# Two transformer layers with attention, routed experts and a dense MLP

A Trainium2 kernel in raw Bass, and a series of changes to it. Each change is traced through the code, then its result is given.

Each engine runs its own program over 1024 tokens in eight tiles of 128, and named semaphores order the engines; one PSUM tensor `bank` of eight banks carries every TensorE product. Per layer, TensorE transposes normalized rows, forms queries, keys and values, runs attention over twelve heads and projects the result, while ScalarE evacuates banks and computes exponentials, square roots and Gelu, and VectorE adds, subtracts and normalizes. `gates_by_halves` then interleaves transposes, gate scores and the `positions` counts, and `output_bias` adds the combined expert biases. `experts` loops over the row tiles of each expert with `Fori`, using high and low halves of weights and activations: hidden products use banks 0 to 2, row transposes banks 3 to 5, and outputs banks 6 and 7. In the second layer a dense `mlp` runs before routing.

## The inputs

The reference program's inputs, by name, type and shape:

~~~text
x: float32 [1, 32, 32, 384]
L0_conv_qkv_w: float32 [1152, 384]
L0_conv_qkv_b: float32 [1152]
L0_conv_proj_w: float32 [384, 384]
L0_conv_proj_b: float32 [384]
L0_ffn_gate_w: float32 [8, 384]
L0_ffn_gate_b: float32 [8]
L0_ffn_w_fc: float32 [8, 1536, 384]
L0_ffn_b_fc: float32 [8, 1536]
L0_ffn_w_proj: float32 [8, 384, 1536]
L0_ffn_b_proj: float32 [8, 384]
L1_conv_wq: float32 [384, 384]
L1_conv_bq: float32 [384]
L1_conv_wk: float32 [384, 384]
L1_conv_bk: float32 [384]
L1_conv_wv: float32 [384, 384]
L1_conv_bv: float32 [384]
L1_conv_wo: float32 [384, 384]
L1_conv_bo: float32 [384]
L1_conv_attn_biases: float32 [12, 2]
L1_conv_ln1_g: float32 [384]
L1_conv_ln1_b: float32 [384]
L1_conv_ln3_g: float32 [384]
L1_conv_ln3_b: float32 [384]
L1_conv_w1: float32 [384, 1536]
L1_conv_b1: float32 [1536]
L1_conv_w2: float32 [1536, 384]
L1_conv_b2: float32 [384]
L1_ffn_gate_w: float32 [384, 6]
L1_ffn_gate_b: float32 [6]
L1_ffn_w1: float32 [6, 384, 1536]
L1_ffn_b1: float32 [6, 1536]
L1_ffn_w2: float32 [6, 1536, 384]
L1_ffn_b2: float32 [6, 384]
~~~

## The kernel

This version passes the check below. Parts that the changes do not touch are left out, as marked.

~~~python
from contextlib import ExitStack
from itertools import groupby
import numpy as np
import concourse.bass as bass
from concourse import mybir
F32 = mybir.dt.float32
F32R = mybir.dt.float32r
BF16 = mybir.dt.bfloat16
U32 = mybir.dt.uint32
I32 = mybir.dt.int32
ALU = mybir.AluOpType
ACT = mybir.ActivationFunctionType
AX = mybir.AxisListType
P = 128
T = 1024
C = 384
META = 4
W = C + META
F = 1536
NT = T // P
NC_ = C // P
NF = F // P
H = 12
D = C // H
HPC = P // D
SCALE = float(D) ** -0.5
HALF = 512
NH = T // HALF
S = 32
V = P // S
ROPE = 8
E0, E1 = 8, 6
EM = 8
TOP = 2
WIDE = 384
NB = WIDE // P
RANK_N = ((320, 256, 320, 320, 256, 256, 256, 256), (384, 256, 384, 384, 320, 320))
NARROW = 256
TILES = EM + TOP * T // NARROW
MOST = T // NARROW
ROWS = TILES + MOST + 2
REGION = T + NARROW
SLOTS = EM * REGION + WIDE
HALVES = 2
TH = NT // HALVES
QT = T // NARROW
CLEARS = 4
H_RING = 3
HELD = 4 * C
QUARTER = 256
NQ = T // QUARTER
HEADS = (0, 4, 8, 1, 2, 3, 5, 6, 7, 9, 10, 11)
DONE_AT = (5, 8, 11)
POOL_HEADS = 2
ROW_DMAS = 4 * (HPC - 1) - (POOL_HEADS - 1)
GROUP = 4
NG = NF // GROUP
ROW_MAX = 96
XN_RING = 4
P_RING = 4
PAIR_RING = 2
PART = T // HPC
EVACS = 2 * HPC
PAIRS = H * NT // 2 - 1
LEAD = 13
NEG = 2
def build(nc, a, out):
    with ExitStack() as ctx:
        program(nc, a, out, ctx)
# ... lines 70 to 78 left out
def maxima_at(u):
    return 1 + (u % NT == 0)
# ... lines 81 to 86 left out
ALONE_FROM = alone_from()
def scores_at(u):
    return 0 if u >= ALONE_FROM and (u - ALONE_FROM) % 2 else 4
def program(nc, a, out, ctx):
    def sb(name, shape, dt=F32, where=ctx):
        return where.enter_context(nc.sbuf_tensor(name, shape, dt))
    def sem(name):
        return ctx.enter_context(nc.semaphore(name))
    grouped = [nc.dram_tensor(f"grouped{n}", (SLOTS, W), F32, kind="Internal").ap() for n in range(2)]
    residual = [nc.dram_tensor("residual0", (T + P, C), F32, kind="Internal").ap(), out]
    LN_PE = {0: 0, 1: NT, 3: 2 * NT, 4: 3 * NT, 5: 4 * NT}
    BY_HALVES = (1, 4, 5)
    ROOTS = {k: sum(2 if j in BY_HALVES else 1 for j in range(k)) for k in range(6)}
    XN = {0: 0, 1: NT, 3: 2 * NT, 4: 3 * NT, 5: 4 * NT}
# ... lines 101 to 117 left out
    def h_tile(f, n_own):
        at = f % (HELD // n_own) * n_own
        return held[:, at:at + n_own]
# ... lines 121 to 213 left out
    bank = ctx.enter_context(nc.psum_tensor("bank", [P, 8, HALF], F32))
    G = {}
    def named(name):
        if name not in G:
            G[name] = sem(name)
        return G[name]
    EACH = {"qk_mm": NT, "qk": NT, "qk_tr": NT, "hi": NT, "lo": NT, "v_mm": NT, "v": NT,
# ... lines 221 to 224 left out
    def since(n, name, value):
        return named(name), n * EACH[name] + value
# ... lines 227 to 230 left out
        def load(name, dst, src):
            sp.dma_start(dst, src).then_inc(named(name), 16)
            loads[name] = loads.get(name, 0) + 16
        def attention_weights(n, pre):
            load(f"{pre}w", w_qkv[:, :, :], a[f"{pre}qkv"].rearrange("(c p) n -> p c n", p=P))
            load(f"{pre}w", b_qkv[:, :], a[f"{pre}bqkv"].partition_broadcast(P))
            load(f"{pre}bias_o", b_o[:, :], a[f"{pre}bo"].partition_broadcast(P))
# ... lines 238 to 317 left out
    TABLES = 8
    CONST = 16 * 5
    FFC = [32, 64, 80]
# ... lines 321 to 323 left out
        def step(ins):
            n[0] += 1
            ins.then_inc(done, 1)
            pool.wait_ge(done, n[0])
# ... lines 328 to 359 left out
    def tables(pool):
# ... lines 361 to 367 left out
        pool.iota(tile_no[:, :], pattern=[[1, ROWS]], base=0, channel_multiplier=0,
                  allow_small_or_imprecise_dtypes=True).then_inc(done, 1)
        pool.memset(rows[:, 0, :], 0.0).then_inc(done, 1)
        pool.wait_ge(done, 6)
        pool.iota(row_token[:, 0:1], pattern=[[0, 1]], base=T, channel_multiplier=1,
                  allow_small_or_imprecise_dtypes=True).then_inc(done, 1)
        rank_tables(pool)
        pool.iota(lanes[:, :], pattern=[[1, EM]], base=0, channel_multiplier=0,
                  allow_small_or_imprecise_dtypes=True).then_inc(done, 1)
        pool.wait_ge(done, TABLES)
    def runs(of):
# ... lines 379 to 383 left out
    def rank_tables(pool):
        done, n = named("ranked"), 0
        for k in range(2):
            pool.iota(ranked[:, k, 0, 1:EM], pattern=[[-1, EM - 1]], base=EM - 2, channel_multiplier=0,
                      allow_small_or_imprecise_dtypes=True).then_inc(done, 1)
            pool.memset(ranked[:, k, 0, 0:1], 2.0e6).then_inc(done, 1)
            n += 2
# ... lines 391 to 404 left out
    def exchange(pool, n, pre, n_e):
# ... lines 406 to 416 left out
        PUT = 16
# ... lines 418 to 493 left out
    def _(pool):
        pool.memset(ident[:, :], 0.0).then_inc(named("id0"), 1)
        pool.wait_ge(named("id0"), 1)
        pool.affine_select(out=ident[:, :], in_=ident[:, :], compare_op=ALU.not_equal, fill=1.0, base=0,
                           pattern=[[-1, P]], channel_multiplier=1).then_inc(named("ident"), 1)
        pool.wait_ge(named("ident"), 1)
        tables(pool)
        for n, pre in enumerate(("l0", "l1")):
# ... lines 502 to 528 left out
            else:
                pool.wait_ge(named("cleared"), 16 * 2 * CLEARS)
                pool.iota(row_token, pattern=[[P, NT]], base=0, channel_multiplier=1,
                          allow_small_or_imprecise_dtypes=True).then_inc(named("row_token"), 1)
                pool.wait_ge(*since(n, "proj_add", NT))
                pool.memset(nothing[:, :, :], 0.0).then_inc(named("h_zero"), 1)
# ... lines 535 to 540 left out
    def _(dve):
# ... lines 542 to 546 left out
        def stats(src, t):
            step(dve.bn_stats(bn_raw[:, t, :], src[:, t, :]))
            dve.bn_aggr(bn_mv[:, t, :], bn_raw[:, t, :]).then_inc(named("stats"), 1)
# ... lines 550 to 586 left out
        def qkv(n, pre):
            dve.wait_ge(named(f"{pre}w"), 32)
            if n:
                dve.wait_ge(named("l1trig"), 16)
            for t in range(NT + 1):
                if t < NT:
                    b = 3 * (t % 2)
                    dve.wait_ge(*since(n, "qk_mm", t + 1))
                    if t:
                        dve.wait_ge(*since(n, "qk_tr", t))
                    for i in range(2):
                        ins = dve.tensor_tensor(qk_tok[:, C * i:C * i + C], bank[:, b + i, 0:C],
                                                b_qkv[:, C * i:C * i + C], ALU.add)
                    if n:
                        step(ins)
                        ins = rope(t)
                    ins.then_inc(named("qk"), 1)
                if t:
                    u = t - 1
                    dve.wait_ge(*since(n, "hi", u + 1))
                    if u % 2 == 0 and u >= 4:
                        dve.wait_ge(named(f"{pre}first{u // 2 % 2}"), 16 * 3 * (u // 4))
                        dve.wait_ge(named(f"{pre}stack{u // 2 % 2}"), 16 * ROW_DMAS * (u // 4))
                    for i in range(2):
                        tok = slice(P * (u % 2), P * (u % 2) + P)
                        ins = dve.tensor_tensor(stage[:, u // 2 % 2, 2 * i + 1, :, tok],
                                                bank[:, 6 + i, 0:C].rearrange("p (c q) -> p c q", c=NC_),
                                                stage[:, u // 2 % 2, 2 * i, :, tok].bitcast(F32), ALU.subtract)
                    ins.then_inc(named("lo"), 1)
                if t < NT:
                    dve.wait_ge(*since(n, "v_mm", t + 1))
                    dve.tensor_tensor(v_tok[:, t, :], bank[:, b + 2, 0:C], b_qkv[:, 2 * C:3 * C],
                                      ALU.add).then_inc(named("v"), 1)
# ... lines 620 to 634 left out
        def attention(n, pre):
            order = maxima_order()
            at = [0]
            def maxima(count):
                for _ in range(count):
                    if at[0] == len(order):
                        return
                    kind, h, t = order[at[0]]
                    dve.wait_ge(*since(n, "mx_mm", at[0] + 1))
                    pair = 2 * (at[0] % 2)
                    if kind == "tile":
# ... lines 646 to 774 left out
        def output_bias(k):
# ... lines 776 to 787 left out
            dve.wait_ge(named("b2_add"), NT * (k + 1))
        def high_weights(pre, index):
            dve.wait_ge(named(f"{pre}w1_in"), 16 * index + 16)
            for i in range(NG):
                own = slice(F // NG * i, F // NG * (i + 1))
                dve.tensor_copy(w1_hi[:, :, own], w1[:, :, own]).then_inc(named(f"{pre}w1_hi"), 1)
                low_weights(pre, index, False, i)
# ... lines 795 to 806 left out
        def experts(k, pre, n_e):
            def rows_low(g):
                for b in range(NB):
                    own = slice(b * P, b * P + P)
                    dve.wait_ge(named(f"{pre}x_hi"), NB * g + (b + 1))
                    dve.tensor_tensor(xt_lo[:, :, own], bank[:, 3 + b, 0:C].rearrange("p (c q) -> p c q", c=NC_),
                                      xt_hi[:, :, own].bitcast(F32), ALU.subtract).then_inc(named(f"{pre}x_lo"), 1)
            rows_low(0)
            low_weights(pre, k, True)
            dve.wait_ge(named("plan"), k + 1)
            for r in range(n_e):
                n_tiles = dve.value_load(plan[0:1, 0, r:r + 1], min_val=1, max_val=MOST)
                first = dve.value_load(plan[0:1, 1, r:r + 1], min_val=0, max_val=TILES)
                first_block = dve.value_load(plan[0:1, 2, r:r + 1], min_val=0, max_val=TILES * NB)
                with dve.Fori(0, n_tiles) as i:
                    rows_low(first + i + 1)
                if r + 1 < n_e:
                    high_weights(pre, k + r + 1)
                    for i in range(NG):
                        if i < NG - 1:
                            dve.wait_ge(named(f"{pre}w2_free{i}"), first + n_tiles)
                        else:
                            dve.wait_ge(named(f"{pre}y_mm"), first_block + n_tiles * -(-RANK_N[k][r] // P))
                        if i == 0:
                            dve.wait_ge(named(f"{pre}w2_in"), 16 * (k + r + 1) + 16)
                        own = slice(GROUP * i, GROUP * i + GROUP)
                        dve.tensor_copy(w2_hi[:, own, :], w2[:, own, :]).then_inc(named(f"{pre}w2_hi"), 1)
                        low_weights(pre, k + r + 1, True, i)
# ... lines 835 to 838 left out
        def mlp(normalize_half):
# ... lines 840 to 846 left out
            for q in range(QT):
                for f in range(NF):
                    at = NF * q + f
                    dve.wait_ge(named("hT_hi"), at + 1)
                    dve.tensor_tensor(h_lo[:, f, 0:NARROW], h_tile(f, NARROW),
                                      h_hi[:, f, 0:NARROW].bitcast(F32), ALU.subtract).then_inc(named("hT_low"), 1)
# ... lines 853 to 875 left out
        attention(0, "l0")
        project(0, "l0", x_res, lambda half: normalize(1, x_res, 1e-5, flat, half))
        route(0, "l0", E0)
        take_back()
        normalize_twice(1e-6, 1e-5)
        qkv(1, "l1")
        attention(1, "l1")
        project(1, "l1", flat, lambda half: normalize(4, flat, 1e-5, None, half))
        mlp(lambda half: normalize(5, x_res, 1e-5, flat, half))
        route(1, "l1", E1)
    @block.scalar
    def _(act):
        preloads = [0]
        def root(k, half=None):
            of = slice(0, NT) if half is None else slice(half * NT // 2, (half + 1) * NT // 2)
            act.wait_ge(named("var"), ROOTS[k] + (half or 0) + 1)
            act.activation(std[:, of], var_eps[:, of], ACT.Sqrt).then_inc(named("std"), 1)
        def to_xT(k, aff=None, between=None, then=None):
            if aff is not None:
                act.wait_ge(named("const"), CONST)
            if k in BY_HALVES:
                root(k, 0)
            if between is not None:
                between()
            for t in range(NT):
                if k in BY_HALVES and t == 2:
                    root(k, 1)
                    if then is not None:
                        preload(then)
                act.wait_ge(named("ln_tr"), LN_PE[k] + t + 1)
                tok = slice(t * P, (t + 1) * P)
                if aff is None:
                    ins = act.activation(xT[:, :, tok], bank[:, t % 4, 0:C].rearrange("p (c q) -> p c q", c=NC_),
                                         ACT.Copy)
                else:
                    for c in range(NC_):
                        ins = act.activation(xT[:, c, tok], bank[:, t % 4, c * P:(c + 1) * P], ACT.Identity,
                                             scale=affine[:, aff, 0, c:c + 1], bias=affine[:, aff, 1, c:c + 1])
                ins.then_inc(named("xT"), 1)
        def high_halves(n, pre):
            for t in range(NT):
                act.wait_ge(*since(n, "qk_tr", t + 1))
                if t % 2 == 0 and t >= 4:
                    act.wait_ge(named(f"{pre}first{t // 2 % 2}"), 16 * 3 * (t // 4))
                    act.wait_ge(named(f"{pre}stack{t // 2 % 2}"), 16 * ROW_DMAS * (t // 4))
                    act.wait_ge(*since(n, "act_rows", 2 * (t - 2)))
                    act.wait_ge(*since(n, "pool_rows", 2 * (t - 2)))
                for i in range(2):
                    ins = act.activation(stage[:, t // 2 % 2, 2 * i, :, P * (t % 2):P * (t % 2) + P],
                                         bank[:, 6 + i, 0:C].rearrange("p (c q) -> p c q", c=NC_), ACT.Copy)
                ins.then_inc(named("hi"), 1)
                act.wait_ge(*since(n, "hi", t + 1))
                for j in range(HPC):
                    for stack, kind in ((q_stack, 0), (k_stack, 2)):
                        ins = act.activation(stack[0:D, j:H:HPC, t * P:(t + 1) * P],
                                             stage[D * j:D * j + D, t // 2 % 2, kind, :,
                                                   P * (t % 2):P * (t % 2) + P].bitcast(F32), ACT.Copy)
                    if j in (0, HPC - 1):
                        ins.then_inc(named("act_rows"), 1)
        def softmax(n, pre):
            def keep(h, i):
                part, sums = divmod(i, 2)
                c, j = divmod(HEADS[h], HPC)
                to = den if sums else attT
                act.activation(to[D * j:D * j + D, c, part * PART:part * PART + PART],
                               bank[D * part:D * part + D, 6 + h % 2, sums * PART:sums * PART + PART],
                               ACT.Copy).then_inc(named("acc_copy"), 1)
            act.wait_ge(*since(n, "v_mm", NT))
            for u in range(H * NT):
                h, kt = divmod(u, NT)
                act.wait_ge(*since(n, "st", u + 1))
                if u >= P_RING:
                    act.wait_ge(*since(n, "pv", u - P_RING + 1))
                    act.wait_ge(*since(n, "pair", min((u - P_RING) // 2 + 1, PAIRS)))
                b = scores_at(u)
                act.activation(probs[:, u % P_RING, :], bank[:, b:b + 2, :].rearrange("p a b -> p (a b)"), ACT.Exp,
                               scale=SCALE).then_inc(named("exp"), 1)
                if h and 3 <= kt < 7:
                    act.wait_ge(*since(n, "pv", NT * h))
                    act.wait_ge(*since(n, "den_mm", NT // 2 * h))
                    keep(h - 1, 2 * (kt - 3))
                    keep(h - 1, 2 * (kt - 3) + 1)
            act.wait_ge(*since(n, "pv", NT * H))
            act.wait_ge(*since(n, "den_mm", PAIRS))
            for i in range(EVACS):
                keep(H - 1, i)
        def preload(func):
            act.activation(idle[:, :], ident[0:1, 0:1], func).then_inc(named("preload"), 1)
            preloads[0] += 1
            act.wait_ge(named("preload"), preloads[0])
        def high_weights(pre, index, second):
            for i in range(NG):
                if i == 0:
                    act.wait_ge(named(f"{pre}w2_in" if second else f"{pre}w1_in"), 16 * index + 16)
                if second:
                    own = slice(GROUP * i, GROUP * i + GROUP)
                    act.activation(w2_hi[:, own, :], w2[:, own, :], ACT.Copy).then_inc(named(f"{pre}w2_hi"), 1)
                else:
                    own = slice(F // NG * i, F // NG * (i + 1))
                    act.activation(w1_hi[:, :, own], w1[:, :, own], ACT.Copy).then_inc(named(f"{pre}w1_hi"), 1)
        def mlp_gelu():
            act.wait_ge(named("ffc"), FFC[1])
            for q in range(QT):
                for f in range(NF):
                    at = NF * q + f
                    act.wait_ge(named("ff_h"), at + 1)
                    if at >= HELD // NARROW:
                        act.wait_ge(named("hT_low"), at - HELD // NARROW + 1)
                    act.activation(h_tile(f, NARROW), bank[:, f % H_RING, 0:NARROW], ACT.Gelu,
                                   bias=b1[:, E0 + E1, f:f + 1]).then_inc(named("ff_g"), 1)
                    act.wait_ge(named("ff_g"), at + 1)
                    act.activation(h_hi[:, f, 0:NARROW], h_tile(f, NARROW),
                                   ACT.Copy).then_inc(named("hT_hi"), 1)
        def experts(k, pre, n_e, func, row):
            def rows_high(g):
                for b in range(NB):
                    own = slice(b * P, b * P + P)
                    act.wait_ge(named(f"{pre}x_tr"), NB * g + (b + 1))
                    act.activation(xt_hi[:, :, own], bank[:, 3 + b, 0:C].rearrange("p (c q) -> p c q", c=NC_),
                                   ACT.Copy).then_inc(named(f"{pre}x_hi"), 1)
            def gelus(g, n_own, lane):
                for f in range(NF):
                    act.wait_ge(named(f"{pre}h"), g * NF + (f + 1))
                    if f >= HELD // n_own:
                        act.wait_ge(named(f"{pre}h_lo"), g * NF + (f - HELD // n_own + 1))
                    act.activation(h_tile(f, n_own), bank[:, f % H_RING, 0:n_own], func,
                                   bias=b1[:, bass.ds(lane + row, 1), f]).then_inc(named(f"{pre}g"), 1)
                    act.wait_ge(named(f"{pre}g"), g * NF + (f + 1))
                    act.activation(h_hi[:, f, 0:n_own], h_tile(f, n_own),
                                   ACT.Copy).then_inc(named(f"{pre}h_hi"), 1)
            preload(func)
            rows_high(0)
            act.wait_ge(named("plan"), k + 1)
            for r in range(n_e):
                n_own = RANK_N[k][r]
                blocks = -(-n_own // P)
                n_tiles = act.value_load(plan[0:1, 0, r:r + 1], min_val=1, max_val=MOST)
                first = act.value_load(plan[0:1, 1, r:r + 1], min_val=0, max_val=TILES)
                first_block = act.value_load(plan[0:1, 2, r:r + 1], min_val=0, max_val=TILES * NB)
                lane = act.value_load(plan[0:1, 3, r:r + 1], min_val=0, max_val=n_e - 1)
                with act.Fori(0, n_tiles) as i:
                    g = first + i
                    gb = first_block + i * blocks
                    gelus(g, n_own, lane)
                    rows_high(g + 1)
                    act.wait_ge(named(f"{pre}whose"), 5 * g + 5)
                    act.wait_ge(named(f"{pre}y_out"), gb * 16 + 16)
                    for b in range(blocks):
                        own = min(P, n_own - b * P)
                        act.wait_ge(named(f"{pre}y_mm"), gb + (b + 1))
                        act.activation(y_tile[0:own, b, :], bank[0:own, 6 + b % 2, 0:C], ACT.Copy,
                                       scale=gate[0:own, b:b + 1]).then_inc(named(f"{pre}y_sb"), 1)
        def gap(k):
            for half in range(HALVES):
                of = slice(TH * half, TH * half + TH)
                act.wait_ge(named("gap"), HALVES * k + half + 1)
                act.activation(gates[:, 1, of], gates[:, 0, of], ACT.Exp).then_inc(named("gap_exp"), 1)
        root(0)
        to_xT(0)
        high_halves(0, "l0")
        softmax(0, "l0")
        high_weights("l0", 0, False)
        to_xT(1, then=ACT.Exp)
        gap(0)
        high_weights("l0", 0, True)
        experts(0, "l0", E0, ACT.Gelu_apprx_tanh, 0)
        root(2)
        root(3)
        to_xT(3, 0)
        high_halves(1, "l1")
        softmax(1, "l1")
        high_weights("l1", 0, False)
        to_xT(4, 1, then=ACT.Gelu)
        high_weights("l1", 0, True)
        mlp_gelu()
        to_xT(5, between=lambda: high_weights("l1", 1, False), then=ACT.Exp)
        gap(1)
        high_weights("l1", 1, True)
        experts(1, "l1", E1, ACT.Gelu, E0)
    @block.tensor
    def _(pe):
        def transposes(k, after=None):
            pe.wait_ge(named("ident"), 1)
            for t in range(NT):
                if t < 4 and after is not None:
                    after(t)
                turn(k, t)
            pe.wait_ge(named("xT"), LN_PE[k] + NT)
        def turn(k, t):
            pe.wait_ge(named("xn"), XN[k] + t + 1)
            if t >= 4:
                pe.wait_ge(named("xT"), LN_PE[k] + t - 3)
            tile = flat[:, t, :] if k in (1, 5) else xn[:, t % XN_RING, :]
            for c in range(NC_):
                ins = pe.transpose(bank[:, t % 4, c * P:(c + 1) * P], tile[:, c * P:(c + 1) * P], ident[:, :])
            ins.then_inc(named("ln_tr"), 1)
        def gate_scores(n, k, n_e, t):
            pe.wait_ge(named("xT"), LN_PE[k] + t + 1)
            if t == 0:
                pe.wait_ge(named("const"), CONST)
            at = t % TH * EM
            for c in range(NC_):
                ins = pe.matmul(bank[:, 4 + t // TH, at:at + n_e], xT[:, c, t * P:(t + 1) * P], w_gate[:, n, c, 0:n_e],
                                start=(c == 0), stop=(c == NC_ - 1))
            ins.then_inc(named("gate_mm"), 1)
        def positions(n, half):
            pe.wait_ge(named("routed"), HALVES * n + half + 1)
            to = bank[:, 6 + half, 0:TH * EM].rearrange("p (t e) -> p t e", t=TH)
            for i in range(TH):
                t = TH * half + i
                ins = pe.matmul(to[:, i, :], tri[:, :], routed[:, t, :], start=True, stop=(t == 0))
                for was in range(t):
                    ins = pe.matmul(to[:, i, :], ones_b[:, :], routed[:, was, :], start=False, stop=(was == t - 1))
            if half == HALVES - 1:
                for t in range(NT):
                    ins = pe.matmul(bank[:, 7, TH * EM:TH * EM + EM], ones_b[:, :], routed[:, t, :],
                                    start=(t == 0), stop=(t == NT - 1))
            ins.then_inc(named("counted"), 1)
        def gates_by_halves(n, k, n_e, after):
            for t in range(NT):
                if t < 4:
                    after(t)
                turn(k, t)
                if t:
                    gate_scores(n, k, n_e, t - 1)
                if t == NT - 2:
                    positions(n, 0)
            gate_scores(n, k, n_e, NT - 1)
            positions(n, 1)
        def qkv(n, pre):
            pe.wait_ge(named(f"{pre}w"), 32)
            def product(t, i):
                for c in range(NC_):
                    ins = pe.matmul(bank[:, 3 * (t % 2) + i, 0:C], xT[:, c, t * P:(t + 1) * P],
                                    w_qkv[:, c, C * i:C * i + C], start=(c == 0), stop=(c == NC_ - 1))
                return ins
            for t in range(NT + 1):
                if t < NT:
                    if t >= 2:
                        pe.wait_ge(*since(n, "v", t - 1))
                    product(t, 0)
                    product(t, 1).then_inc(named("qk_mm"), 1)
                if t:
                    u = t - 1
                    pe.wait_ge(*since(n, "qk", u + 1))
                    if u:
                        pe.wait_ge(*since(n, "lo", u))
                    for i in range(2):
                        for c in range(NC_):
                            ins = pe.transpose(bank[:, 6 + i, c * P:(c + 1) * P],
                                               qk_tok[:, C * i + c * P:C * i + c * P + P], ident[:, :])
                    ins.then_inc(named("qk_tr"), 1)
                if t < NT:
                    product(t, 2).then_inc(named("v_mm"), 1)
            pe.wait_ge(*since(n, "lo", NT))
            pe.wait_ge(*since(n, "v", NT))
        def attention(n, pre):
            order = maxima_order()
            at = [0]
            for i in range(2):
                pe.wait_ge(named(f"{pre}first{i}"), 16 * 3 * NQ // 2)
# ... lines 1137 to 1139 left out
            if n:
                pe.wait_ge(named("bias_of"), H)
            def maxima(count):
                for _ in range(count):
                    if at[0] == len(order):
                        return
                    kind, h, t = order[at[0]]
                    if at[0] >= 2:
                        was, h2, t2 = order[at[0] - 2]
                        if was == "tile":
                            pe.wait_ge(*since(n, "mx_read", NT * h2 + t2 + 1))
                        else:
                            pe.wait_ge(*since(n, "shift", h2 + 1))
                    pair = 2 * (at[0] % 2)
                    tok = slice(t * P, (t + 1) * P)
                    head = HEADS[h]
                    if kind == "tile":
                        if h == NC_ and t == 0:
                            for i in range(2):
                                pe.wait_ge(named(f"{pre}stack{i}"), 16 * ROW_DMAS * NQ // 2)
# ... lines 1160 to 1162 left out
                        for half in range(NH):
                            diag = n and half == own
                            ins = pe.matmul(bank[:, pair + half, :], q_stack[0:ROW_MAX, head, tok],
                                            k_stack[0:ROW_MAX, head, half * HALF:half * HALF + HALF],
                                            start=True, stop=not diag)
                            if diag:
                                o = t * P - own * HALF
                                ins = pe.matmul(bank[:, pair + half, o:o + P], bias_of[:, head, :], key_of[:, :],
                                                start=False, stop=True)
                    else:
                        pe.wait_ge(*since(n, "neg", h + 1))
                        ins = pe.transpose(bank[0:NT, pair, 0:P], neg_max[:, h, :], ident[:, :])
                    ins.then_inc(named("mx_mm"), 1)
                    at[0] += 1
            def values(u):
                h, kt = divmod(u, NT)
                pe.wait_ge(*since(n, "exp", u + 1))
                if kt == 0 and h >= 2:
                    pe.wait_ge(*since(n, "acc_copy", EVACS * (h - 1)))
                head = HEADS[h]
                for j in range(HPC):
                    ins = pe.matmul(bank[D * j:D * j + D, 6 + h % 2, 0:PART], v_tok[:, kt, D * head:D * head + D],
                                    probs[:, u % P_RING, PART * j:PART * j + PART],
                                    start=(kt == 0), stop=(kt == NT - 1), skip_group_check=True)
                if u >= 2 * PAIRS:
                    for j in range(HPC):
                        ins = pe.matmul(bank[D * j:D * j + D, 6 + h % 2, PART:2 * PART], ones_v[:, :],
                                        probs[:, u % P_RING, PART * j:PART * j + PART],
                                        start=False, stop=(kt == NT - 1), skip_group_check=True)
                ins.then_inc(named("pv"), 1)
            def denominators(g):
                h, i = divmod(g, NT // 2)
                pe.wait_ge(*since(n, "pair", g + 1))
                for j in range(HPC):
                    ins = pe.matmul(bank[D * j:D * j + D, 6 + h % 2, PART:2 * PART], ones_v[:, :],
                                    pairs[:, g % PAIR_RING, PART * j:PART * j + PART],
                                    start=False, stop=(i == NT // 2 - 1), skip_group_check=True)
                ins.then_inc(named("den_mm"), 1)
            maxima(LEAD)
            def transposed_scores(u):
# ... lines 1203 to 1209 left out
                b = scores_at(u)
                if u and scores_at(u - 1) == b:
                    pe.wait_ge(*since(n, "exp", u))
                elif u:
                    pe.wait_ge(*since(n, "exp", u - 1))
                own = kt // (HALF // P)
                for half in range(NH):
                    diag = n and half == own
                    ins = pe.matmul(bank[:, b + half, :], k_stack[0:ROW_MAX + 1, head, kt * P:(kt + 1) * P],
                                    q_stack[0:ROW_MAX + 1, head, half * HALF:half * HALF + HALF],
                                    start=True, stop=not diag)
                    if diag:
                        o = kt * P - own * HALF
                        ins = pe.matmul(bank[:, b + half, o:o + P], key_of[:, :], bias_of[:, head, :],
                                        start=False, stop=True)
                ins.then_inc(named("st"), 1)
            for u in range(0, H * NT, 2):
# ... lines 1227 to 1231 left out
                    values(u - 1)
                if u >= 4:
                    denominators(u // 2 - 2)
            values(H * NT - 2)
            denominators(PAIRS - 1)
            values(H * NT - 1)
        def project(n, pre):
            pe.wait_ge(named("w_o"), 16 * (n + 1))
            pe.wait_ge(*since(n, "exp", H * NT))
            for t in range(NT):
                pe.wait_ge(*since(n, "att", NT * (NC_ - 1) + t + 1))
                if t >= 4:
                    pe.wait_ge(*since(n, "proj_add", t - 3))
                for c in range(NC_):
                    ins = pe.matmul(bank[:, t % 4, 0:C], attT[:, c, t * P:(t + 1) * P], w_o[:, c, :],
                                    start=(c == 0), stop=(c == NC_ - 1))
                ins.then_inc(named("proj"), 1)
        def output_bias(k, n_e, ffc):
            pe.wait_ge(named("comb"), k + 1)
            pe.wait_ge(named("ffc"), ffc)
            for t in range(NT):
                if t >= 2:
                    pe.wait_ge(named("combT"), NT * k + t - 1)
                pe.transpose(bank[0:EM, 4 + t % 2, 0:P], comb[:, t, :], ident[:, :]).then_inc(named("comb_tr"), 1)
            for t in range(NT):
                pe.wait_ge(named("combT"), NT * k + t + 1)
                if t >= 2:
                    pe.wait_ge(named("b2_add"), NT * k + t - 1)
                pe.matmul(bank[:, 6 + t % 2, 0:C], combT[0:n_e, t * P:(t + 1) * P], b2[0:n_e, :],
                          start=True, stop=True).then_inc(named("b2_mm"), 1)
            pe.wait_ge(named("b2_add"), NT * (k + 1))
        def experts(k, pre, n_e):
            def rows_turned(g):
                pe.wait_ge(named(f"{pre}x_in"), g * 16 + 16)
                for b in range(NB):
                    for c in range(NC_):
                        ins = pe.transpose(bank[:, 3 + b, c * P:(c + 1) * P], x_tile[:, b, c * P:(c + 1) * P],
                                           ident[:, :])
                    ins.then_inc(named(f"{pre}x_tr"), 1)
            rows_turned(0)
            pe.wait_ge(named("plan"), k + 1)
            for r in range(n_e):
                n_own = RANK_N[k][r]
                blocks = -(-n_own // P)
                n_tiles = pe.value_load(plan[0:1, 0, r:r + 1], min_val=1, max_val=MOST)
                first = pe.value_load(plan[0:1, 1, r:r + 1], min_val=0, max_val=TILES)
                first_block = pe.value_load(plan[0:1, 2, r:r + 1], min_val=0, max_val=TILES * NB)
                with pe.Fori(0, n_tiles) as i:
                    g = first + i
                    gb = first_block + i * blocks
                    pe.wait_ge(named(f"{pre}x_lo"), NB * g + NB)
                    for f in range(NF):
                        if f % (NF // NG) == 0:
                            pe.wait_ge(named(f"{pre}w1_lo"), NG * (k + r) + f // (NF // NG) + 1)
                        if f >= H_RING:
                            pe.wait_ge(named(f"{pre}g"), g * NF + (f - H_RING + 1))
                        n_mm = 0
                        for w_part, x_part in ((w1_lo, xt_hi), (w1_hi, xt_lo), (w1_hi, xt_hi)):
                            for c in range(NC_):
                                ins = pe.matmul(bank[:, f % H_RING, 0:n_own], w_part[:, c, f * P:(f + 1) * P],
                                                x_part[:, c, 0:n_own], start=(n_mm == 0), stop=(n_mm == 3 * NC_ - 1))
                                n_mm += 1
                        ins.then_inc(named(f"{pre}h"), 1)
                    rows_turned(g + 1)
                    for b in range(blocks):
                        if b >= 2:
                            pe.wait_ge(named(f"{pre}y_sb"), gb + (b - 1))
                        for f in range(NF):
                            if b == 0:
                                if f % GROUP == 0:
                                    pe.wait_ge(named(f"{pre}w2_lo"), NG * (k + r) + f // GROUP + 1)
                                pe.wait_ge(named(f"{pre}h_lo"), g * NF + (f + 1))
                            for h_part, w_part in ((h_lo, w2_hi), (h_hi, w2_lo), (h_hi, w2_hi)):
                                ins = pe.matmul(bank[:, 6 + b % 2, 0:C], h_part[:, f, b * P:b * P + P], w_part[:, f, :],
                                                start=(f == 0 and h_part is h_lo),
                                                stop=(f == NF - 1 and w_part is w2_hi and h_part is h_hi))
                            if b == blocks - 1 and f % GROUP == GROUP - 1 and f < NF - 1:
                                ins.then_inc(named(f"{pre}w2_free{f // GROUP}"), 1)
                        ins.then_inc(named(f"{pre}y_mm"), 1)
        def mlp():
            def hidden(q):
                pe.wait_ge(named("xT_low"), NT // QT * (q + 1))
                tok = slice(q * NARROW, (q + 1) * NARROW)
                for f in range(NF):
                    pe.wait_ge(named("l1w1_lo"), f // (NF // NG) + 1)
                    if q or f >= H_RING:
                        pe.wait_ge(named("ff_g"), NF * q + f - H_RING + 1)
                    n_mm = 0
                    for w_part, low in ((w1_lo, False), (w1_hi, True), (w1_hi, False)):
                        for c in range(NC_):
                            x_part = xT_lo[:, c, tok] if low else rows_hi[:, 2 * q:2 * q + 2, c * P:(c + 1) * P]
                            ins = pe.matmul(bank[:, f % H_RING, 0:NARROW], w_part[:, c, f * P:(f + 1) * P], x_part,
                                            start=(n_mm == 0), stop=(n_mm == 3 * NC_ - 1))
                            n_mm += 1
                    ins.then_inc(named("ff_h"), 1)
            def outputs(q):
                for i in range(NT // QT):
                    t = NT // QT * q + i
                    if t >= 2:
                        pe.wait_ge(named("ff_add"), t - 1)
                    pe.matmul(bank[:, 6 + t % 2, 0:C], ones[0:1, :], b2[0:1, :], start=True, stop=False)
                    for f in range(NF):
                        if i == 0:
                            pe.wait_ge(named("hT_low"), NF * q + f + 1)
                            pe.wait_ge(named("l1w2_lo"), f // GROUP + 1)
                        for last, (h_part, w_part) in enumerate(((h_lo, w2_hi), (h_hi, w2_lo), (h_hi, w2_hi))):
                            ins = pe.matmul(bank[:, 6 + t % 2, 0:C], h_part[:, f, i * P:(i + 1) * P],
                                            w_part[:, f, :], start=False, stop=(f == NF - 1 and last == 2))
                    ins.then_inc(named("ff_y"), 1)
            pe.wait_ge(named("ffc"), FFC[1])
            for q in range(QT):
                hidden(q)
                outputs(q)
        transposes(0)
        qkv(0, "l0")
        attention(0, "l0")
        project(0, "l0")
        gates_by_halves(0, 1, E0, lambda t: pe.wait_ge(*since(0, "proj_add", t + 5)))
        output_bias(0, E0, FFC[0])
        experts(0, "l0", E0)
        transposes(3)
        qkv(1, "l1")
        attention(1, "l1")
        project(1, "l1")
        transposes(4, lambda t: pe.wait_ge(*since(1, "proj_add", t + 5)))
        mlp()
        gates_by_halves(1, 5, E1, lambda t: pe.wait_ge(named("ff_g"), QT * NF))
        output_bias(1, E1, FFC[2])
        experts(1, "l1", E1)
def kernel(**inputs):
    import concourse.bacc as bacc
    from concourse.bass_utils import run_bass_kernel_spmd
    i = {k: np.asarray(v) for k, v in inputs.items()}
    def turned(w):
        return np.ascontiguousarray(np.swapaxes(w, -1, -2))
    def by_channel(v, n):
        return np.ascontiguousarray(np.moveaxis(v.reshape(v.shape[:-1] + (n, P)), -1, 0))
    pair = np.arange(ROPE, dtype=np.float32)
    angles = np.arange(T, dtype=np.float32)[:, None] / (np.float32(10000.0) ** (np.float32(2.0) * pair / np.float32(D)))
    trig = np.stack([np.cos(angles), np.sin(angles)]).astype(np.float32).reshape(2, NT, P, ROPE).transpose(2, 0, 1, 3)
    arrays = {
# ... lines 1373 to 1388 left out
    }
    nc = bacc.Bacc("TRN2", target_bir_lowering=False, num_devices=1)
    arrays = {f"in_{k}": np.ascontiguousarray(v) for k, v in arrays.items()}
    aps = {k[3:]: nc.dram_tensor(k, v.shape, mybir.dt.from_np(v.dtype), kind="ExternalInput").ap()
           for k, v in arrays.items()}
    out = nc.dram_tensor("out_x", (T + P, C), F32, kind="ExternalOutput").ap()
# ... lines 1395 to 1398 left out
~~~

## The check

Each version is built for the chip and then run in the instruction-level simulator with its race detector on. The run must end, and the outputs must be finite and agree with the reference within bounds. A version can fail by a data race (a PSUM bank conflict among them), a semaphore race, a deadlock, NaN or inf, wrong values, a read of memory that it has not written, or a refusal by the build. The simulator fills memory that was never written with NaN and refuses most reads of bytes that still belong to an earlier tile.

## Change 1, to the kernel above

~~~diff
--- before.py
+++ after.py
@@ -1035,7 +1035,7 @@
         high_halves(0, "l0")
         softmax(0, "l0")
         high_weights("l0", 0, False)
-        to_xT(1, then=ACT.Exp)
+        to_xT(1)
         gap(0)
         high_weights("l0", 0, True)
         experts(0, "l0", E0, ACT.Gelu_apprx_tanh, 0)
@@ -1045,20 +1045,29 @@
         high_halves(1, "l1")
         softmax(1, "l1")
         high_weights("l1", 0, False)
-        to_xT(4, 1, then=ACT.Gelu)
+        to_xT(4, 1)
         high_weights("l1", 0, True)
         mlp_gelu()
-        to_xT(5, between=lambda: high_weights("l1", 1, False), then=ACT.Exp)
+        to_xT(5, between=lambda: high_weights("l1", 1, False))
         gap(1)
         high_weights("l1", 1, True)
         experts(1, "l1", E1, ACT.Gelu, E0)
+    SPARE = slice(C, C + P)
+    BUSY_AT_LN = {0: 36, 3: 80, 4: 0}
+    BUSY_HALF, BUSY_BIAS, BUSY_EXPERTS = 8, 3, 12
     @block.tensor
     def _(pe):
+        def busy(count, at=7):
+            for _ in range(count):
+                pe.matmul(bank[:, at, SPARE], ident[:, :], ident[:, :], start=True, stop=True)
         def transposes(k, after=None):
             pe.wait_ge(named("ident"), 1)
+            busy(BUSY_AT_LN[k], 0)
             for t in range(NT):
                 if t < 4 and after is not None:
                     after(t)
+                if t == 4 and k in BY_HALVES:
+                    busy(BUSY_HALF)
                 turn(k, t)
             pe.wait_ge(named("xT"), LN_PE[k] + NT)
         def turn(k, t):
@@ -1095,6 +1104,8 @@
             for t in range(NT):
                 if t < 4:
                     after(t)
+                if t == 4:
+                    busy(BUSY_HALF)
                 turn(k, t)
                 if t:
                     gate_scores(n, k, n_e, t - 1)
@@ -1259,7 +1270,9 @@
                     pe.wait_ge(named("b2_add"), NT * k + t - 1)
                 pe.matmul(bank[:, 6 + t % 2, 0:C], combT[0:n_e, t * P:(t + 1) * P], b2[0:n_e, :],
                           start=True, stop=True).then_inc(named("b2_mm"), 1)
+                busy(BUSY_BIAS, 0)
             pe.wait_ge(named("b2_add"), NT * (k + 1))
+            busy(BUSY_EXPERTS, 0)
         def experts(k, pre, n_e):
             def rows_turned(g):
                 pe.wait_ge(named(f"{pre}x_in"), g * 16 + 16)
@@ -1339,6 +1352,7 @@
                                             w_part[:, f, :], start=False, stop=(f == NF - 1 and last == 2))
                     ins.then_inc(named("ff_y"), 1)
             pe.wait_ge(named("ffc"), FFC[1])
+            busy(BUSY_HALF, 0)
             for q in range(QT):
                 hidden(q)
                 outputs(q)
~~~

The change adds `busy`, which issues identity matmuls into columns `SPARE` of bank 0 or 7 at several points of the tensor stream, and drops the preloads in `to_xT`. Two things are to be checked: whether `busy` at `t == 4` on bank 7 spares every byte still to be read and every open accumulation group, and whether each `busy` on bank 0 spares columns that ScalarE still reads.

`SPARE` is columns 384 to 511, but the Trainium skill's page "PSUM — Partial Sum Buffer" bars two engines from one bank and quadrant at any columns, so order decides. Bank 7's last earlier readers are `keep` in `softmax` and, before `gates_by_halves(1, 5, ...)`, the additions counted by `ff_add`. At `t == 4`, `turn` has waited for four tiles normalized with the `std` that `root(k, 0)` signals behind `softmax` on ScalarE's strict FIFO queue. In `gates_by_halves`, tile 2's score has also waited for `xT` at `LN_PE[k] + 3`. That copy follows `root(k, 1)`, whose variance covers tiles 4 to 7, hence the last addition. `positions` opens its groups later.

On bank 0, `transposes(0)` has no predecessor. Before `transposes(3)`, PE's `h_lo` wait guards its reads of `h_hi`, which ScalarE writes after awaiting `g` for that gelu, so all 12 bank reads are over. `output_bias` follows `xT` at `LN_PE[k] + 8`, and `mlp` follows `xT` at 32. Later readers await `ln_tr`, `h` or `ff_h`, raised afterwards.

Verdict: it passes the check.

Result: the version passed the check.

## Change 2, on top of change 1

~~~diff
--- before.py
+++ after.py
@@ -1035,7 +1035,7 @@
         high_halves(0, "l0")
         softmax(0, "l0")
         high_weights("l0", 0, False)
-        to_xT(1)
+        to_xT(1, then=ACT.Exp)
         gap(0)
         high_weights("l0", 0, True)
         experts(0, "l0", E0, ACT.Gelu_apprx_tanh, 0)
@@ -1045,10 +1045,10 @@
         high_halves(1, "l1")
         softmax(1, "l1")
         high_weights("l1", 0, False)
-        to_xT(4, 1)
+        to_xT(4, 1, then=ACT.Gelu)
         high_weights("l1", 0, True)
         mlp_gelu()
-        to_xT(5, between=lambda: high_weights("l1", 1, False))
+        to_xT(5, between=lambda: high_weights("l1", 1, False), then=ACT.Exp)
         gap(1)
         high_weights("l1", 1, True)
         experts(1, "l1", E1, ACT.Gelu, E0)
@@ -1109,8 +1109,7 @@
                 turn(k, t)
                 if t:
                     gate_scores(n, k, n_e, t - 1)
-                if t == NT - 2:
-                    positions(n, 0)
+            positions(n, 0)
             gate_scores(n, k, n_e, NT - 1)
             positions(n, 1)
         def qkv(n, pre):
@@ -1270,9 +1269,7 @@
                     pe.wait_ge(named("b2_add"), NT * k + t - 1)
                 pe.matmul(bank[:, 6 + t % 2, 0:C], combT[0:n_e, t * P:(t + 1) * P], b2[0:n_e, :],
                           start=True, stop=True).then_inc(named("b2_mm"), 1)
-                busy(BUSY_BIAS, 0)
             pe.wait_ge(named("b2_add"), NT * (k + 1))
-            busy(BUSY_EXPERTS, 0)
         def experts(k, pre, n_e):
             def rows_turned(g):
                 pe.wait_ge(named(f"{pre}x_in"), g * 16 + 16)
@@ -1352,7 +1349,6 @@
                                             w_part[:, f, :], start=False, stop=(f == NF - 1 and last == 2))
                     ins.then_inc(named("ff_y"), 1)
             pe.wait_ge(named("ffc"), FFC[1])
-            busy(BUSY_HALF, 0)
             for q in range(QT):
                 hidden(q)
                 outputs(q)
~~~

The change restores the `then` preloads, moves `positions(n, 0)` behind the loop of `gates_by_halves`, and removes `busy` from `output_bias` and `mlp`. Two things are to be checked: whether `routed` reaches the count awaited by `positions(n, 0)` without the later `gate_scores(n, k, n_e, NT - 1)`, and whether each preload in `to_xT` completes without waiting on later tensor work.

`positions(n, 0)` awaits `routed` at `HALVES * n + 1` and of it reads only `routed[:, 0]` to `routed[:, 3]`, whose scores lie in bank 4. Behind the loop, tiles 0 to 6 have been scored, seven `gate_mm` increments; in the version it starts from the same wait stood behind six. Tile 7 scores into bank 5 and belongs to the count of `positions(n, 1)`. The loop's own waits come first now: VectorE normalizes inside `project` and `mlp`, called before `route`, and ScalarE runs `to_xT` before `gap`, so `xn` and `xT` do not hang on `counted`.

Each preload follows `root(k, 1)`, which awaits `var` at 3, 7 and 9 for `k` of 1, 4 and 5. Those variances need tiles 4 to 7 of sums whose matmuls, in `project` or `outputs`, PE issues before the transposes of that `k`. The preload itself awaits its own increment: counts 1, 3 and 4, with 2 and 5 taken by `experts`. Where `busy` is gone, bank 0's next group still opens with `start=(n_mm == 0)`.

Verdict: it passes the check.

Result: the version passed the check.

## Change 3, on top of change 2

~~~diff
--- before.py
+++ after.py
@@ -1104,12 +1104,11 @@
             for t in range(NT):
                 if t < 4:
                     after(t)
-                if t == 4:
-                    busy(BUSY_HALF)
                 turn(k, t)
                 if t:
                     gate_scores(n, k, n_e, t - 1)
-            positions(n, 0)
+                if t == NT - 2:
+                    positions(n, 0)
             gate_scores(n, k, n_e, NT - 1)
             positions(n, 1)
         def qkv(n, pre):
@@ -1269,7 +1268,9 @@
                     pe.wait_ge(named("b2_add"), NT * k + t - 1)
                 pe.matmul(bank[:, 6 + t % 2, 0:C], combT[0:n_e, t * P:(t + 1) * P], b2[0:n_e, :],
                           start=True, stop=True).then_inc(named("b2_mm"), 1)
+                busy(BUSY_BIAS, 0)
             pe.wait_ge(named("b2_add"), NT * (k + 1))
+            busy(BUSY_EXPERTS, 0)
         def experts(k, pre, n_e):
             def rows_turned(g):
                 pe.wait_ge(named(f"{pre}x_in"), g * 16 + 16)
@@ -1349,6 +1350,7 @@
                                             w_part[:, f, :], start=False, stop=(f == NF - 1 and last == 2))
                     ins.then_inc(named("ff_y"), 1)
             pe.wait_ge(named("ffc"), FFC[1])
+            busy(BUSY_HALF, 0)
             for q in range(QT):
                 hidden(q)
                 outputs(q)
~~~

The change drops `busy` from `gates_by_halves`, puts `positions(n, 0)` back at `t == NT - 2`, and restores `busy` in `output_bias` and `mlp`. Two things are to be checked: whether `routed` reaches its first-half count without needing `turn(k, NT - 1)`, and whether the restored `busy` matmuls on bank 0 leave intact every column that another engine still reads there.

At `t == NT - 2` PE has issued `gate_scores` for tiles 0 to 5, six `gate_mm` increments. Tiles 0 to 3 score into bank 4, within columns 0 to 31, and `positions(n, 0)` asks for the first-half count, 1 or 3, and reads `routed[:, 0]` to `routed[:, 3]`. `turn(k, NT - 1)` feeds tile 7, which scores into bank 5 under the second count, awaited by `positions(n, 1)` after that score. The kernel above holds this wait behind the same six increments. Without `busy`, the first write to bank 7 in `gates_by_halves` is by `positions(n, 1)`, whose groups open with `start=True`.

On bank 0, `gate_scores` for tile 7 awaits `xT` at 16 or 40, so ScalarE has copied all eight transposes before `output_bias`. The `after` waits had already reached `proj_add` 8 or `ff_g` 48, covering the projection and the MLP. Bias work reads banks 4 to 7. For `mlp`, `transposes(4)` ends at `xT` 32. The next bank 0 readers await `h` or `ff_h`, which PE raises after `busy`, and its matmuls complete in program order.

Verdict: it passes the check.

Result: the version passed the check.

## Change 4, on top of change 1

~~~diff
--- before.py
+++ after.py
@@ -1035,7 +1035,7 @@
         high_halves(0, "l0")
         softmax(0, "l0")
         high_weights("l0", 0, False)
-        to_xT(1)
+        to_xT(1, then=ACT.Exp)
         gap(0)
         high_weights("l0", 0, True)
         experts(0, "l0", E0, ACT.Gelu_apprx_tanh, 0)
@@ -1045,10 +1045,10 @@
         high_halves(1, "l1")
         softmax(1, "l1")
         high_weights("l1", 0, False)
-        to_xT(4, 1)
+        to_xT(4, 1, then=ACT.Gelu)
         high_weights("l1", 0, True)
         mlp_gelu()
-        to_xT(5, between=lambda: high_weights("l1", 1, False))
+        to_xT(5, between=lambda: high_weights("l1", 1, False), then=ACT.Exp)
         gap(1)
         high_weights("l1", 1, True)
         experts(1, "l1", E1, ACT.Gelu, E0)
@@ -1062,7 +1062,7 @@
                 pe.matmul(bank[:, at, SPARE], ident[:, :], ident[:, :], start=True, stop=True)
         def transposes(k, after=None):
             pe.wait_ge(named("ident"), 1)
-            busy(BUSY_AT_LN[k], 0)
+            busy(BUSY_AT_LN[k])
             for t in range(NT):
                 if t < 4 and after is not None:
                     after(t)
~~~

The change restores the `then` preloads and moves the `busy` matmuls at the head of `transposes` from bank 0 to bank 7. Two things are to be checked: whether `busy` in `transposes(3)` leaves intact the bank 7 columns that ScalarE may still be copying to `y_tile`, and whether the waits on `preload` match the increments issued with the restored calls.

In `experts`, output block `b` goes to `bank[:, 6 + b % 2, 0:C]`. The last rank of layer 0 has `RANK_N[0][7]` of 256, so `blocks` is 2 and block 1 fills bank 7. PE awaits `y_sb` only under `if b >= 2`, which two blocks never reach. After the last `y_mm` increment PE enters `transposes(3)`, where the sole wait before `busy` is `ident` at 1, met long before. It then issues 80 matmuls of `busy`, now with the default `at=7`.

ScalarE starts on that same `y_mm` count and copies `bank[0:own, 6 + b % 2, 0:C]` of block 1 to `y_tile`, on all 128 partitions. Columns 0 to 383 and 384 to 511 are disjoint, but the Trainium skill's page "PSUM — Partial Sum Buffer" counts any two engines in one bank and quadrant as colliding, and the reader can get wrong data. No wait puts the copy before `busy`, so it is a data race.

The preloads are in step: five calls raise counts 1 to 5, each awaited on the engine that raises it.

Verdict: it fails with a data race.

Result: the version failed with a data race.

~~~text
PsumBankConflict: PSUM bank conflict (core 0): Activation READ(bank) and the earlier PE WRITE(bank) both use PSUM bank 7, partitions 0-31, and nothing orders them: the earlier instruction is PE instruction #3160 and engine Activation is only synchronized with PE instructions through #3150. Two engines may not access one 2048-byte PSUM bank within the same 32-partition quadrant at the same time, reads included and whether or not their bytes overlap (here partitions 0-127 on PE and 0-127 on Activation): the bank is one single-ported RAM per partition and the hardware does not arbitrate. On trn2 the NEFF runs to completion and NRT reports TRAINIUM_NC_ERROR_TYPE_PSUM_COLLISION (NRT_EXEC_COMPLETED_WITH_ERR, code 1004), a colliding read can return corrupted data and a colliding Activation or DVE write is mostly dropped; measured for every pairing of a PE write, an Activation read or write and a DVE read or write in one block, clean across quadrants and across banks. Order the two with a semaphore wait, or put them on different banks. (neuron-cc's scheduler fences such pairs, in a pass concourse does not run; Tile serializes the accesses to each PSUM bank.)
[cut]
~~~

## Change 5, on top of change 1

~~~diff
--- before.py
+++ after.py
@@ -1035,7 +1035,7 @@
         high_halves(0, "l0")
         softmax(0, "l0")
         high_weights("l0", 0, False)
-        to_xT(1)
+        to_xT(1, then=ACT.Exp)
         gap(0)
         high_weights("l0", 0, True)
         experts(0, "l0", E0, ACT.Gelu_apprx_tanh, 0)
@@ -1045,10 +1045,10 @@
         high_halves(1, "l1")
         softmax(1, "l1")
         high_weights("l1", 0, False)
-        to_xT(4, 1)
+        to_xT(4, 1, then=ACT.Gelu)
         high_weights("l1", 0, True)
         mlp_gelu()
-        to_xT(5, between=lambda: high_weights("l1", 1, False))
+        to_xT(5, between=lambda: high_weights("l1", 1, False), then=ACT.Exp)
         gap(1)
         high_weights("l1", 1, True)
         experts(1, "l1", E1, ACT.Gelu, E0)
@@ -1066,8 +1066,6 @@
             for t in range(NT):
                 if t < 4 and after is not None:
                     after(t)
-                if t == 4 and k in BY_HALVES:
-                    busy(BUSY_HALF)
                 turn(k, t)
             pe.wait_ge(named("xT"), LN_PE[k] + NT)
         def turn(k, t):
~~~

The change restores the `then` preloads in `to_xT` and removes the `busy(BUSY_HALF)` call at `t == 4` in `transposes`. Two things are to be checked: whether the next accumulation group on bank 7, in `outputs`, begins correctly without those matmuls before it, and whether `root(k, 1)` and the preload after it finish without needing transposes that wait on ScalarE's later `xT` increments.

`transposes` is called with 0, 3 and 4, so the removed line acted only for `k` of 4: eight matmuls on bank 7. The next group there is tile 1 in `outputs`, opened by the `ones` matmul with `start=True` and continued by 36 matmuls with `start=False` on the same columns `0:C`. By the Trainium skill's page "PSUM — Partial Sum Buffer", such a first matmul clears the bank's written bits over its quadrants and overwrites, so what stood there is irrelevant. Bank 7's last reader, `keep`, precedes `to_xT(4, ...)` on ScalarE's strict FIFO queue, and `transposes(4)` ends by awaiting `xT` at 32.

ScalarE copies tiles 0 and 1, then `root(4, 1)` awaits `var` at 7. On PE, `turn` of tiles 4 and 5 needs `xT` 25 and 26, both given; tile 6 needs 27, which follows the root. The variance needs `project(1, "l1")`, issued before any of these transposes. For `k` of 1 and 5 it needs `project(0, "l0")` and `outputs`, likewise earlier. Each preload then awaits only its own increment.

Verdict: it passes the check.

Result: the version passed the check.
